# A change to a kernel

A Trainium2 kernel in Tile for eight cores. Each change is traced through the code before it is run; then its result is given, and at the end why.

## The inputs

From the reference program:

~~~python
kernel_name = 'mk_seq_preln_d1_jaxref_r8_60cff7'
_drawn_inputs = setup_float32
def setup_float32(seed: int=0):
    np.random.seed(seed)
    _w = jnp.asarray
    def _L0_attn_setup():
        import jax, jax.numpy as jnp
        import numpy as np
        D_MODEL, D_STATE, BATCH, SEQ_LEN = (128, 64, 4, 512)
        key = jax.random.key(0)
        k1, k2, k3, k4 = jax.random.split(key, 4)
        x = jax.random.normal(k1, (BATCH, SEQ_LEN, D_MODEL), dtype=jnp.float32)
        A = jax.random.normal(k2, (D_STATE, D_STATE), dtype=jnp.float32) * 0.01
        B = jax.random.normal(k3, (D_STATE, D_MODEL), dtype=jnp.float32) * 0.01
        C = jax.random.normal(k4, (D_MODEL, D_STATE), dtype=jnp.float32) * 0.01
        D = jnp.ones((D_MODEL,), dtype=jnp.float32)
        return {'x': x, 'A': A, 'B': B, 'C': C, 'D': D}
    _L0_attn_in = _L0_attn_setup()
    def _L0_ffn_setup():
        import jax, jax.numpy as jnp
        import numpy as np
        B, S, H, F, E = (1, 256, 128, 256, 8)
        def _swiglu(x, wg, wu, wd):
            return jax.nn.silu(x @ wg.T) * (x @ wu.T) @ wd.T
        key = jax.random.key(0)
        ks = jax.random.split(key, 8)
        sc = 1.0 / np.sqrt(H)
        scf = 1.0 / np.sqrt(F)
        return {'hidden_states': jax.random.normal(ks[0], (B, S, H), jnp.float32), 'gate_w': jax.random.normal(ks[1], (E, H), jnp.float32) * sc, 'shared_gate': jax.random.normal(ks[2], (F, H), jnp.float32) * sc, 'shared_up': jax.random.normal(ks[3], (F, H), jnp.float32) * sc, 'shared_down': jax.random.normal(ks[4], (H, F), jnp.float32) * scf, 'r_gate': jax.random.normal(ks[5], (E, F, H), jnp.float32) * sc, 'r_up': jax.random.normal(ks[6], (E, F, H), jnp.float32) * sc, 'r_down': jax.random.normal(ks[7], (E, H, F), jnp.float32) * scf}
    _L0_ffn_in = _L0_ffn_setup()
    _d = {'L0_attn_x': _L0_attn_in['x'], 'L0_attn_A': _L0_attn_in['A'], 'L0_attn_B': _L0_attn_in['B'], 'L0_attn_C': _L0_attn_in['C'], 'L0_attn_D': _L0_attn_in['D'], 'L0_ffn_gate_w': _L0_ffn_in['gate_w'], 'L0_ffn_shared_gate': _L0_ffn_in['shared_gate'], 'L0_ffn_shared_up': _L0_ffn_in['shared_up'], 'L0_ffn_shared_down': _L0_ffn_in['shared_down'], 'L0_ffn_r_gate': _L0_ffn_in['r_gate'], 'L0_ffn_r_up': _L0_ffn_in['r_up'], 'L0_ffn_r_down': _L0_ffn_in['r_down']}
    _x0 = _d['L0_attn_x']
    _d['L0_attn_x'] = jax.random.normal(jax.random.fold_in(jax.random.key(0), 1), (16, 512, 128), dtype=_x0.dtype)
    del _x0
    return _d
def setup_float32(seed=0):
    import zlib
    import numpy as np
    out = dict(_drawn_inputs(seed))
    spreads = {'L0_attn_D': (1.0, 0.2)}
    factors = {'L0_attn_A': 35.827, 'L0_attn_B': 4.788, 'L0_attn_C': 4.686}
    for name, (base, spread) in spreads.items():
        noise = np.random.default_rng([zlib.crc32(name.encode()), seed]).standard_normal(out[name].shape)
        drawn = base * np.exp(spread * noise) if base else spread * noise
        out[name] = jnp.asarray(drawn.astype(out[name].dtype))
    for name, factor in factors.items():
        out[name] = (out[name] * factor).astype(out[name].dtype)
    return out
def setup_inputs():
    return {k: jnp.asarray(v).astype(jnp.bfloat16) for k, v in setup_float32(0).items()}
~~~

## The kernel

This version passes the check below.

~~~python
from concourse import bass, mybir
from concourse.libnrt import (
    PhysicalAddress,
    get_dma_mask_from_physical,
    logical_to_physical_core_id,
)
BF = mybir.dt.bfloat16
F16 = mybir.dt.float16
F32 = mybir.dt.float32
I32 = mybir.dt.int32
AF = mybir.ActivationFunctionType
OP = mybir.AluOpType
AX = mybir.AxisListType
ET = mybir.EngineType
NE = 8
CAP = 64
CORES = 8
SHIFT = 319
BIG = 2048
def input_shard_spec():
    eight = ("core_a", "core_b", "hbm")
    four = ("core_b", "hbm")
    return {"L0_attn_x": (eight, None, None)} | {
        n: (four, None, None) for n in ("L0_ffn_r_gate", "L0_ffn_r_up", "L0_ffn_r_down")}
def phys_of(lg, node):
    return logical_to_physical_core_id(lg % 128, node, trn_type="TRN2")
def die_of(arm):
    rank = arm.logical % CORES
    base = arm.logical - rank
    first = rank - rank % 4
    return rank, base, first, [phys_of(base + first + i, arm.node_id_4) for i in range(4)]
def sent_by(arm):
    return sum(bin(get_dma_mask_from_physical(arm.pa.phys, to)).count("1") for to in die_of(arm)[3])
def kernel(tc, ins, outs):
    nc = tc.nc
    V, S, G, T, Y = nc.vector, nc.scalar, nc.gpsimd, nc.tensor, nc.sync
    x_in = ins["L0_attn_x"]
    out = outs[0]
    with (
        tc.sbuf_pool(name="sb", bufs=1) as sb,
        tc.tile_pool(name="psf", bufs=6, space=bass.MemoryType.PSUM) as psf,
        tc.tile_pool(name="psx", bufs=1, space=bass.MemoryType.PSUM) as psx,
        tc.sbuf_pool(name="rot", bufs=3) as rot,
    ):
        def st(name, shape, dt=BF):
            return sb.tile(shape, dt, name=name, tag=name)
        cnt = [0]
        def ps(dt=F32):
            cnt[0] += 1
            t = psf.tile([128, 512], F32, name=f"ps{cnt[0]}", tag="t")
            return t[:] if dt == F32 else t[:].bitcast(dt)
        x_sb = st("x_sb", [128, 2, 2, 2, 128])
        epst = st("epst", [128, 1], F32)
        G.memset(epst[:], 1e-5)
        warm = st("warm", [128, 1], F32)
        for k, q in ((0, Y), (1, S)):
            q.dma_start(
                out=x_sb[:, k].rearrange("p s j d -> p s (j d)"),
                in_=x_in[:, k * 256:(k + 1) * 256, :].rearrange("s (p j) d -> p s (j d)", j=2),
            )
        S.activation(warm[:], epst[:], AF.Sqrt, bias=epst[:], scale=1.0)
        own = st("own", [128, 2, 3, 256])
        for i, nm in enumerate(("L0_ffn_r_gate", "L0_ffn_r_up")):
            Y.dma_start(out=own[:, :, i], in_=ins[nm][:, :, :].rearrange("e (p j) h -> p e (j h)", j=2))
        Y.dma_start(out=own[:, :, 2], in_=ins["L0_ffn_r_down"][:, :, :].rearrange("e h f -> h e f"))
        Bn = st("Bn", [64, 128])
        Y.dma_start(out=Bn[:], in_=ins["L0_attn_B"][:, :])
        A = ins["L0_attn_A"]
        acol = st("acol", [128, 1])
        Y.dma_start(out=acol[:], in_=bass.AP(getattr(A, "tensor", A), 0, [[0, 2], [65, 64], [1, 1]]))
        Dcol = st("Dcol", [128, 1])
        Y.dma_start(out=Dcol[:], in_=ins["L0_attn_D"][:].rearrange("(p o) -> p o", o=1))
        C = ins["L0_attn_C"]
        Cn = st("Cn", [128, 128])
        Y.dma_start(out=Cn[:].rearrange("p (i c) -> p i c", i=2), in_=bass.AP(getattr(C, "tensor", C), 0, [[64, 128], [0, 2], [1, 64]]))
        gwn = st("gwn", [8, 128])
        Y.dma_start(out=gwn[:], in_=ins["L0_ffn_gate_w"][:, :])
        shr = st("shr", [128, 3, 256])
        for i, nm in enumerate(("L0_ffn_shared_gate", "L0_ffn_shared_up")):
            Y.dma_start(out=shr[:, i], in_=ins[nm][:, :].rearrange("(p j) h -> p (j h)", j=2))
        Y.dma_start(out=shr[:, 2], in_=ins["L0_ffn_shared_down"][:, :])
        mhalf = st("mhalf", [128, 4], F32)
        G.memset(mhalf[:], -0.5)
        ones = st("ones", [128, 128])
        G.memset(ones[:], 1.0)
        onesh = st("onesh", [128, 128], F16)
        G.memset(onesh[:], 1.0)
        CTb = st("CTb", [128, 2, 128])
        identb = st("identb", [128, 128], BF)
        G.affine_select(identb[:], ones[:], [[-1, 128]], OP.is_equal, 0.0, base=0, channel_multiplier=1)
        identh = st("identh", [128, 128], F16)
        G.affine_select(identh[:], onesh[:], [[-1, 128]], OP.is_equal, 0.0, base=0, channel_multiplier=1)
        us = st("us", [128, 128])
        w1 = st("w1", [128, 128])
        eoff = st("eoff", [128, 2, 8])
        ei = st("ei", [128, 2, 8], I32)
        iota = st("iota", [128, 8, CAP], F16)
        iota2 = st("iota2", [128, 8, CAP], F16)
        ioi = st("ioi", [128, 8, CAP], I32)
        npi = st("npi", [128, 1], I32)
        npm = st("npm", [128, 1], F32)
        def consts_late():
            G.memset(CTb[:], 0.0)
            G.affine_select(us[:], ones[:], [[1, 128]], OP.is_gt, 0.0, base=0, channel_multiplier=-1)
            G.affine_select(w1[:], us[:], [[-1, 128]], OP.not_equal, -float(BIG), base=0, channel_multiplier=1)
            G.iota(ei[:], [[0, 2], [256, 8]], base=0, channel_multiplier=0)
            G.tensor_copy(eoff[:], ei[:])
            G.iota(ioi[:], [[256, 8], [1, CAP]], base=-BIG, channel_multiplier=0)
            G.tensor_copy(iota[:], ioi[:])
            G.iota(npi[:], [[0, 1]], base=SHIFT, channel_multiplier=-1)
            G.tensor_copy(npm[:], npi[:])
            G.tensor_scalar(npm[64:128], npm[64:128], float(CAP - 256), None, OP.add)
        class LN:
            def __init__(self, nm, n, src, dst):
                self.n, self.src, self.dst = n, src, dst
                self.stt = st(nm + "st", [128, n, 6], F32)
                self.mv = st(nm + "mv", [128, n, 2], F32)
                self.std = st(nm + "std", [128, n], F32)
                self.rstd = st(nm + "rstd", [128, n], F32)
                self.nb = st(nm + "nb", [128, n], F32)
            def stats(self, *js):
                for j in js:
                    V.bn_stats(self.stt[:, j], self.src(j))
            def aggr(self):
                for j in range(self.n):
                    V.bn_aggr(self.mv[:, j], self.stt[:, j])
            def sqrt(self):
                S.activation(self.std[:], self.mv[:, :, 1], AF.Sqrt, bias=epst[:], scale=1.0)
            def recip(self, nb=True):
                V.reciprocal(self.rstd[:], self.std[:])
                if nb:
                    V.scalar_tensor_tensor(self.nb[:], self.mv[:, :, 0], -1.0, self.rstd[:], OP.mult, OP.mult)
            def rsqrt_pool(self):
                G.tensor_scalar(self.std[:], self.mv[:, :, 1], 1e-5, None, OP.add)
                G.tensor_tensor(self.rstd[:], self.std[:], mhalf[:, 0:self.n], OP.pow)
            def nbias_pool(self):
                G.tensor_tensor(self.nb[:], self.mv[:, :, 0], self.rstd[:], OP.mult)
                G.tensor_scalar(self.nb[:], self.nb[:], -1.0, None, OP.mult)
            def nbias(self):
                V.scalar_tensor_tensor(self.nb[:], self.mv[:, :, 0], -1.0, self.rstd[:], OP.mult, OP.mult)
            def apply(self, j, e):
                if e is S:
                    S.activation(self.dst(j), self.src(j), AF.Identity, bias=self.nb[:, j:j + 1], scale=self.rstd[:, j:j + 1])
                else:
                    e.tensor_scalar(self.dst(j), self.src(j), self.mv[:, j, 0:1], self.rstd[:, j:j + 1], OP.subtract, OP.mult)
        xn = st("xn", [128, 2, 4, 128])
        xnT = st("xnT", [128, 2, 2, 256])
        hT = st("hT", [128, 512])
        smallT = st("smallT", [128, 72])
        diagD = st("diagD", [128, 128])
        BT, gwT = smallT[:, 0:64], smallT[:, 64:72]
        X1 = [psx.tile([128, 512], F32, name=f"X1{s}", tag=f"X1{s}") for s in range(2)]
        x2n = st("x2n", [128, 2, 4, 128])
        x2nT = st("x2nT", [128, 2, 512])
        mine = [st(f"mine{i}", [128, 768]) for i in range(2)]
        Wsh = st("Wsh", [128, 768])
        WG = [st(f"WG{i}", [128, 4, 512]) for i in range(2)]
        WD = [st(f"WD{i}", [128, 4, 256]) for i in range(2)]
        def wgu(e, i, b):
            o = i * 256 + b * 128
            return Wsh[:, o:o + 128] if e == 8 else WG[e % 2][:, e // 2, o:o + 128]
        def wdn(e, b):
            o = b * 128
            return Wsh[:, 512 + o:640 + o] if e == 8 else WD[e % 2][:, e // 2, o:o + 128]
        Dc32 = st("Dc32", [128, 1], F32)
        def x1blk(k, m):
            return X1[k][:, m * 128:(m + 1) * 128]
        stp = {}
        def small_b():
            stp[0] = ps(BF)
            T.transpose(stp[0][:, 0:64], Bn[:], identb[0:64, 0:64])
        def small_b_ev():
            S.copy(BT, stp[0][:, 0:64])
        def small_d():
            G.tensor_copy(Dc32[:], Dcol[:])
            G.tensor_scalar(diagD[:], identb[:], Dc32[:, 0:1], None, OP.mult)
        def small_c():
            stp[1] = ps(BF)
            T.transpose(stp[1][:, 0:128], Cn[:], identb[:])
            T.transpose(stp[1][:, 128:136], gwn[:], identb[0:8, 0:8])
        def small_c_ev():
            S.copy(CTb[0:64, 0], stp[1][0:64, 0:128])
            S.copy(CTb[64:128, 1], stp[1][64:128, 0:128])
            S.copy(gwT, stp[1][:, 128:136])
        def x1_init(k):
            T.matmul(X1[k][:], identb[:], x_sb[:, k].rearrange("p s j d -> p (s j d)"), start=True, stop=False,
                     skip_group_check=True)
        xtp = {}
        def xn_T(k, s):
            tp = xtp[k, s] = ps(BF)
            for j in range(2):
                T.transpose(tp[:, j * 128:(j + 1) * 128], xn[:, k, 2 * s + j], identb[:])
        def xn_ev(k, s, e):
            (S.copy if e is S else V.tensor_copy)(xnT[:, k, s].rearrange("d (p j) -> d j p", j=2),
                                                  xtp[k, s][:, 0:256].rearrange("d (j p) -> d j p", j=2))
        bus = {}
        def bu(k):
            b = bus[k] = ps()
            for s in range(2):
                T.matmul(b[64 * s:64 * s + 64, 0:256], BT, xnT[:, k, s], start=True, stop=True)
        def scan(k, lo=0, hi=256):
            c = k * 256 + lo
            V.tensor_tensor_scan(hT[:, c:k * 256 + hi], acol[:, 0:1].to_broadcast([128, hi - lo]), bus[k][:, lo:hi],
                                 0.0 if c == 0 else hT[:, c - 1:c], OP.mult, OP.add)
        def dmm(k):
            for m in range(4):
                T.matmul(x1blk(k, m), xnT[:, k, m // 2].rearrange("d (p j) -> d j p", j=2)[:, m % 2], diagD[:],
                         start=False, stop=False, skip_group_check=True)
        def cmm(k):
            for j in range(2):
                T.matmul(X1[k][:].rearrange("p (s j d) -> p j s d", s=2, j=2)[:, j],
                         hT[:, k * 256:(k + 1) * 256].rearrange("c (p j) -> c j p", j=2)[:, j],
                         CTb[:], start=False, stop=False, skip_group_check=True)
        hots = st("hots", [128, 4, 2, 8])
        class R:
            def __init__(self, q):
                self.q, self.k, self.s = q, q // 2, q % 2
                self.slh = st(f"slh{q}", [128, 2], F16)
                self.slot = st(f"slot{q}", [128, 2], F32)
                self.sc = st(f"sc{q}", [128, 2], F32)
                self.oh = hots[:, q]
                self.mx = st(f"mx{q}", [128, 2], F32)
                self.th = st(f"th{q}", [128, 2], F32)
                self.srow = st(f"srow{q}", [128, 256], F16)
                self.P = st(f"P{q}", [128, 2, 8 * CAP])
                self.PT = st(f"PT{q}", [128, 4, 256])
        def x2_T(r):
            r.bank = ps()
            for j in range(2):
                T.transpose(r.bank.bitcast(BF)[:, j * 128:(j + 1) * 128], x2n[:, r.k, 2 * r.s + j], identb[:])
        def x2_ev(r, e=S):
            (S.copy if e is S else V.tensor_copy)(x2nT[:, r.k, r.s * 256:(r.s + 1) * 256], r.bank.bitcast(BF)[:, 0:256])
        def logits(r):
            for j in range(2):
                o = r.s * 256 + j * 128
                T.matmul(r.bank[:, 128 + j * 8:136 + j * 8], x2nT[:, r.k, o:o + 128], gwT, start=True, stop=True,
                         skip_group_check=True)
        def top(r):
            V.tensor_reduce(r.mx[:], r.bank[:, 128:144].rearrange("p (j e) -> p j e", j=2), AX.X, OP.max)
        def hot(r):
            V.tensor_tensor(r.oh, r.bank[:, 128:144].rearrange("p (j e) -> p j e", j=2),
                            r.mx[:].unsqueeze(2).to_broadcast([128, 2, 8]), OP.is_equal)
        def score(r):
            S.activation(r.th[:], r.mx[:], AF.Tanh, scale=0.5)
        def cums(r):
            r.cum = r.bank[:, 144:160].rearrange("p (j e) -> p j e", j=2)
            T.matmul(r.cum, identb[:], eoff[:], start=True, stop=False, skip_group_check=True)
            T.matmul(r.cum, w1[:], r.oh, start=False, stop=False, skip_group_check=True)
            T.matmul(r.cum[:, 1], ones[:], r.oh[:, 0], start=False, stop=True, skip_group_check=True)
        def slots(r):
            V.tensor_reduce(r.slot[:], r.cum, AX.X, OP.min)
        def slots_h(r, e):
            e.tensor_copy(r.slh[:], r.slot[:])
        def scores(r, e):
            e.tensor_scalar(r.sc[:], r.th[:], 0.5, 0.5, OP.mult, OP.add)
        full = st("full", [1, 1], I32)
        cnb = {}
        def counts():
            cnb[0] = ps()
            for j in range(2):
                T.matmul(cnb[0][0:1, 0:32], ones[:, 0:1], hots[:, :, j], start=(j == 0), stop=(j == 1), skip_group_check=True)
        def flag():
            V.tensor_reduce(full[:], cnb[0][0:1, 0:32], AX.X, OP.max)
        over = {}
        def load_flag():
            over["n"] = nc.values_load(full[0:1, 0:1], engines=[ET.PE, ET.DVE, ET.Activation, ET.Pool, ET.SP], min_val=0,
                                       max_val=256)
        def mkP(r, j, e=V, dst=None, iota=iota):
            e.tensor_scalar((dst or r.P)[:, j], iota[:].rearrange("p e r -> p (e r)"), r.slot[:, j:j + 1], r.sc[:, j:j + 1],
                            OP.is_equal, OP.mult)
        def srows(r, bank=None):
            r.srp = bank or ps()
            for j in range(2):
                T.matmul(r.srp[:, j * 128:(j + 1) * 128], r.slh[:, j:j + 1].to_broadcast([128, 128]), identh[:],
                         start=True, stop=True)
        def srow_ev(r):
            S.activation(r.srow[:], r.srp[:, 0:256], AF.Identity, bias=npm[:], scale=1.0)
        def mkPT(r, c, e=V, dst=None):
            e.tensor_scalar((dst or r.PT)[:, c], r.srow[:], float(512 * c - BIG + SHIFT), None, OP.is_equal)
        def idle(n):
            tp = ps()
            for _ in range(n):
                T.matmul(tp[:, 0:128], ones[:], ones[:], start=True, stop=True)
        wtp = {}
        def w_T(src, w):
            tp = wtp[w] = ps(BF)
            for i in range(2):
                for j in range(2):
                    o = i * 256 + j * 128
                    T.transpose(tp[:, o:o + 128], src[:, i, j * 128:(j + 1) * 128], identb[:])
            for j in range(2):
                o = 512 + j * 128
                T.transpose(tp[:, o:o + 128], src[:, 2].rearrange("d (q j) -> d j q", j=2)[:, j], identb[:])
        def w_ev(w, dst, lo, hi, e=S):
            (S.copy if e is S else V.tensor_copy)(dst[:, lo:hi], wtp[w][:, lo:hi])
        def share(W, lo, sem):
            for arm in tc.SwitchCoreId([ET.Pool], n=512):
                rank, base, first, peers = die_of(arm)
                for i in range(2):
                    for n in (1, 2, 3, 0):
                        to = peers[(rank + n) % 4]
                        pa = PhysicalAddress.from_phys(to)
                        cc.remote_dma(W[i][:, rank - first], mine[i][:, lo:lo + W[i].shape[2]], remote_sem=cc.sems[sem],
                                      pid=pa.pnc, routing_id=pa.rid, local_sem=cc.sems[6],
                                      dma_engine_mask=get_dma_mask_from_physical(arm.pa.phys, to))
                cc.wait_inc(cc.sems[sem], 2 * sent_by(arm), acquire=[w[:] for w in W])
        recv = [st(f"recv{q}", [128, 8, 256]) for q in range(4)]
        class F:
            o, bank, bank2, bank3, part = "", None, None, None, 4
            def __init__(self, q):
                self.q, self.k, self.s = q, q // 2, q % 2
                self.gu, self.rg, self.ra, self.yps = {}, {}, {}, {}
                self.P, self.PT = r[q].P, r[q].PT
        def gather(f, j):
            if j == 0:
                f.gp = f.bank or ps()
            T.matmul(f.gp, x2n[:, f.k, f.s * 2 + j], f.P[:, j], start=(j == 0), stop=(j == 1))
        def gather_ev(f):
            f.xs = rot.tile([128, 8 * CAP], BF, name=f"xs{f.q}", tag="xs" + f.o, bufs=4)
            S.copy(f.xs[:], f.gp)
        def sh_mm(f):
            f.sp = [ps(), ps()]
            for i in range(2):
                for b in range(2):
                    T.matmul(f.sp[i][:, b * 256:(b + 1) * 256], wgu(8, i, b),
                             x2nT[:, f.k, f.s * 256:(f.s + 1) * 256], start=True, stop=True)
        def sh_silu(f):
            f.sg = rot.tile([128, 512], BF, name=f"sg{f.q}", tag="sg", bufs=2)
            S.activation(f.sg[:], f.sp[0], AF.Silu)
        def sh_mul(f):
            f.sa = rot.tile([128, 512], BF, name=f"sa{f.q}", tag="sa", bufs=2)
            V.tensor_tensor(f.sa[:], f.sg[:], f.sp[1], OP.mult)
        def sh_dn(f):
            for j in range(2):
                for b in range(2):
                    T.matmul(x1blk(f.k, f.s * 2 + j), f.sa[:, b * 256 + j * 128:b * 256 + (j + 1) * 128], wdn(8, b),
                             start=False, stop=False, skip_group_check=True)
        def gu_mm(f, h, i):
            f.gu[h, i] = (f.bank if i == 0 else f.bank3) or ps()
            for e4 in range(4):
                e = 4 * h + e4
                for b in range(2):
                    o = (e4 * 2 + b) * CAP
                    T.matmul(f.gu[h, i][:, o:o + CAP], wgu(e, i, b), f.xs[:, e * CAP:(e + 1) * CAP], start=True, stop=True)
        def silu_table():
            S.activation(warm[:], epst[:], AF.Silu)
        def gu_silu(f, h):
            f.rg[h] = rot.tile([128, 512], BF, name=f"rg{f.q}{h}", tag="rg" + f.o, bufs=16)
            S.activation(f.rg[h][:], f.gu[h, 0], AF.Silu)
        def gu_mul(f, h):
            f.ra[h] = rot.tile([128, 512], BF, name=f"ra{f.q}{h}", tag="ra" + f.o, bufs=16)
            V.tensor_tensor(f.ra[h][:], f.rg[h][:], f.gu[h, 1], OP.mult)
        def dn_mm(f, h):
            if h == 0 or f.part == 2:
                f.yp = f.bank2 or ps()
            for c in (2 * h, 2 * h + 1):
                for b in range(2):
                    for e2 in range(2):
                        o = ((c % 2 * 2 + e2) * 2 + b) * CAP
                        T.matmul(f.yp[64 * e2:64 * e2 + 64, c * 128:(c + 1) * 128], f.ra[h][:, o:o + CAP],
                                 wdn(2 * c + e2, b), start=(b == 0), stop=(b == 1), skip_group_check=True)
            f.yps[2 * h // f.part] = f.yp
        def y_ev(f, h=0):
            if h == 0:
                f.y = rot.tile([128, 512], BF, name=f"y{f.q}", tag="y" + f.o, bufs=4)
            lo, hi = h * f.part * 128, (h + 1) * f.part * 128
            S.copy(f.y[:, lo:hi], f.yps[h][:, lo:hi])
        def ungather(f, h=0):
            for c in range(h * f.part, (h + 1) * f.part):
                for j in range(2):
                    T.matmul(x1blk(f.k, f.s * 2 + j), f.PT[:, c, j * 128:(j + 1) * 128], f.y[:, c * 128:(c + 1) * 128],
                             start=False, stop=(c == 3), skip_group_check=True)
        def fin(f):
            S.copy(recv[f.q][:, 0], X1[f.k][:, f.s * 256:(f.s + 1) * 256])
        def overflow():
            banks = ps(), ps(), ps()
            V.tensor_copy(iota2[:], iota[:])
            with tc.For_i(0, 256 // CAP - 1, 1):
                V.tensor_scalar(iota2[:], iota2[:], float(CAP), None, OP.add)
                for q in range(4):
                    V.tensor_scalar(r[q].srow[:], r[q].srow[:], -float(CAP), None, OP.add)
                    f = F(q)
                    f.o, f.q = "o", f"o{q}"
                    f.bank, f.bank2, f.bank3 = banks
                    f.P = rot.tile([128, 2, 8 * CAP], BF, name=f"Po{q}", tag="Po", bufs=1)
                    f.PT = rot.tile([128, 4, 256], BF, name=f"PTo{q}", tag="PTo", bufs=1)
                    for j in range(2):
                        mkP(r[q], j, V, f.P, iota2)
                    for c in range(4):
                        mkPT(r[q], c, V, f.PT)
                    for j in range(2):
                        gather(f, j)
                    gather_ev(f)
                    for h in range(2):
                        for i in range(2):
                            gu_mm(f, h, i)
                        gu_silu(f, h)
                        gu_mul(f, h)
                        dn_mm(f, h)
                    y_ev(f)
                    ungather(f)
        l1 = [LN(f"l1{k}", 4, lambda m, k=k: x_sb[:, k, m // 2, m % 2], lambda m, k=k: xn[:, k, m]) for k in range(2)]
        l2 = [LN(f"l2{q}", 2, lambda j, q=q: x1blk(q // 2, q % 2 * 2 + j), lambda j, q=q: x2n[:, q // 2, q % 2 * 2 + j])
              for q in range(4)]
        r = [R(q) for q in range(4)]
        f = [F(q) for q in range(4)]
        f[3].part = 2
        with tc.collective(replica_groups=[list(range(8))], shared_outs=[r[:] for r in recv] + [w[:] for w in WG + WD], sems=8) as cc:
            with tc.manual_schedule(engines={ET.PE, ET.DVE, ET.Activation, ET.Pool}):
                idle(12)
                consts_late()
                x1_init(0)
                l1[0].stats(0, 1, 2, 3)
                x1_init(1)
                l1[0].aggr()
                l1[1].stats(2, 3)
                w_T(own[:, 1], 1)
                l1[0].sqrt()
                l1[0].recip(False)
                l1[0].nbias()
                l1[0].apply(2, V)
                small_b()
                w_T(own[:, 0], 0)
                l1[0].apply(3, S)
                l1[0].apply(0, V)
                l1[0].apply(1, V)
                small_b_ev()
                w_ev(1, mine[1], 0, 512, S)
                small_d()
                l1[1].stats(0, 1)
                xn_T(0, 1)
                xn_T(0, 0)
                l1[1].aggr()
                idle(2)
                xn_ev(0, 1, S)
                xn_ev(0, 0, V)
                small_c()
                l1[1].sqrt()
                idle(2)
                w_ev(0, mine[0], 512, 768, V)
                w_ev(1, mine[1], 512, 768, S)
                bu(0)
                l1[1].recip(False)
                small_c_ev()
                dmm(0)
                l1[1].nbias()
                l1[1].apply(0, G)
                scan(0)
                idle(3)
                l1[1].apply(1, S)
                w_T(shr, 2)
                w_ev(0, mine[0], 0, 512, S)
                l1[1].apply(3, V)
                l1[1].apply(2, V)
                cmm(0)
                w_ev(2, Wsh, 512, 768, V)
                w_ev(2, Wsh, 0, 512, S)
                xn_T(1, 0)
                share(WG, 0, 4)
                xn_T(1, 1)
                l2[0].stats(0, 1)
                idle(10)
                xn_ev(1, 0, S)
                l2[0].aggr()
                xn_ev(1, 1, S)
                share(WD, 512, 5)
                l2[1].stats(0, 1)
                l2[0].sqrt()
                bu(1)
                silu_table()
                l2[1].aggr()
                dmm(1)
                l2[0].recip(False)
                l2[1].rsqrt_pool()
                l2[0].apply(1, V)
                idle(10)
                l2[0].apply(0, V)
                scan(1, 0, 128)
                x2_T(r[0])
                idle(7)
                l2[0].nbias()
                scan(1, 128, 256)
                x2_ev(r[0], S)
                l2[1].nbias_pool()
                l2[1].apply(1, V)
                logits(r[0])
                cmm(1)
                top(r[0])
                l2[1].apply(0, S)
                sh_mm(f[0])
                hot(r[0])
                l2[2].stats(0, 1)
                score(r[0])
                x2_T(r[1])
                scores(r[0], G)
                l2[2].aggr()
                cums(r[0])
                l2[3].stats(0, 1)
                idle(5)
                x2_ev(r[1], S)
                l2[2].rsqrt_pool()
                sh_silu(f[0])
                slots(r[0])
                l2[3].aggr()
                logits(r[1])
                sh_mm(f[1])
                mkP(r[0], 0, V)
                mkP(r[0], 1, V)
                gather(f[0], 0)
                sh_mul(f[0])
                sh_silu(f[1])
                slots_h(r[0], G)
                gather(f[0], 1)
                l2[2].nbias_pool()
                idle(2)
                top(r[1])
                gather_ev(f[0])
                l2[3].rsqrt_pool()
                hot(r[1])
                srows(r[0])
                l2[2].apply(0, V)
                sh_dn(f[0])
                score(r[1])
                sh_mul(f[1])
                srow_ev(r[0])
                cums(r[1])
                gu_mm(f[0], 1, 0)
                l2[2].apply(1, S)
                gu_mm(f[0], 0, 1)
                slots(r[1])
                scores(r[1], V)
                gu_mm(f[0], 0, 0)
                gu_silu(f[0], 1)
                slots_h(r[1], V)
                mkP(r[1], 0, V)
                mkPT(r[0], 1, G)
                gu_mm(f[0], 1, 1)
                mkP(r[1], 1, V)
                gu_silu(f[0], 0)
                x2_T(r[2])
                gather(f[1], 0)
                gu_mul(f[0], 1)
                mkPT(r[0], 2, G)
                x2_ev(r[2], S)
                gather(f[1], 1)
                sh_dn(f[1])
                gu_mul(f[0], 0)
                gather_ev(f[1])
                logits(r[2])
                sh_mm(f[2])
                mkPT(r[0], 3, G)
                top(r[2])
                gu_mm(f[1], 0, 0)
                hot(r[2])
                score(r[2])
                l2[3].apply(0, V)
                sh_silu(f[2])
                dn_mm(f[0], 0)
                scores(r[2], V)
                mkPT(r[0], 0, G)
                l2[3].apply(1, V)
                dn_mm(f[0], 1)
                gu_silu(f[1], 0)
                sh_mul(f[2])
                cums(r[2])
                gu_mm(f[1], 1, 0)
                y_ev(f[0])
                l2[3].nbias_pool()
                gu_mm(f[1], 0, 1)
                slots(r[2])
                mkP(r[2], 1, V)
                gu_silu(f[1], 1)
                x2_T(r[3])
                ungather(f[0])
                gu_mul(f[1], 0)
                sh_dn(f[2])
                x2_ev(r[3], V)
                fin(f[0])
                gu_mm(f[1], 1, 1)
                slots_h(r[2], V)
                mkP(r[2], 0, V)
                logits(r[3])
                srows(r[2])
                srows(r[1])
                top(r[3])
                gather(f[2], 0)
                srow_ev(r[2])
                hot(r[3])
                gu_mul(f[1], 1)
                gather(f[2], 1)
                srow_ev(r[1])
                cums(r[3])
                counts()
                mkPT(r[2], 0, V)
                dn_mm(f[1], 0)
                gather_ev(f[2])
                mkPT(r[2], 1, V)
                mkPT(r[1], 0, G)
                mkPT(r[2], 3, V)
                dn_mm(f[1], 1)
                mkPT(r[1], 2, V)
                score(r[3])
                flag()
                mkPT(r[1], 3, V)
                gu_mm(f[2], 0, 1)
                slots(r[3])
                mkPT(r[2], 2, V)
                y_ev(f[1])
                scores(r[3], V)
                gu_mm(f[2], 0, 0)
                mkPT(r[1], 1, G)
                slots_h(r[3], V)
                mkP(r[3], 0, V)
                gu_mm(f[2], 1, 1)
                mkP(r[3], 1, V)
                gu_silu(f[2], 0)
                gu_mm(f[2], 1, 0)
                gather(f[3], 0)
                gu_silu(f[2], 1)
                gather(f[3], 1)
                gu_mul(f[2], 0)
                ungather(f[1])
                gather_ev(f[3])
                gu_mul(f[2], 1)
                dn_mm(f[2], 0)
                fin(f[1])
                gu_mm(f[3], 0, 0)
                dn_mm(f[2], 1)
                gu_silu(f[3], 0)
                gu_mm(f[3], 1, 0)
                srows(r[3])
                y_ev(f[2])
                gu_mm(f[3], 0, 1)
                gu_mm(f[3], 1, 1)
                gu_silu(f[3], 1)
                gu_mul(f[3], 0)
                ungather(f[2])
                srow_ev(r[3])
                gu_mul(f[3], 1)
                sh_mm(f[3])
                fin(f[2])
                dn_mm(f[3], 0)
                mkPT(r[3], 2, V)
                sh_silu(f[3])
                mkPT(r[3], 0, V)
                mkPT(r[3], 1, V)
                dn_mm(f[3], 1)
                mkPT(r[3], 3, V)
                y_ev(f[3], 0)
                sh_mul(f[3])
                y_ev(f[3], 1)
                ungather(f[3], 0)
                ungather(f[3], 1)
                sh_dn(f[3])
                fin(f[3])
            def deliver():
                for arm in tc.SwitchCoreId([ET.Pool, ET.SP], n=512):
                    rank = arm.logical % CORES
                    base = arm.logical - rank
                    node = arm.node_id_4
                    dst = phys_of(base, node)
                    cc.wait_inc(cc.sems[6], 4 * sent_by(arm), acquire_for_writing=[m[:] for m in mine], block_collective=True)
                    if rank:
                        pa = PhysicalAddress.from_phys(dst)
                        mask = get_dma_mask_from_physical(arm.pa.phys, dst)
                        for q in (0, 1, 2, 3):
                            cc.remote_dma(recv[q][:, rank], recv[q][:, 0], remote_sem=cc.sems[7 if q == 3 and rank > 3 else q],
                                          pid=pa.pnc, routing_id=pa.rid, dma_engine_mask=mask)
                    else:
                        lanes = [0] + [bin(get_dma_mask_from_physical(phys_of(base + c, node), dst)).count("1")
                                       for c in range(1, CORES)]
                        ov = out[:, :, :].rearrange("(r s) (k p j) d -> k s p r (j d)", s=2, k=2, j=2)
                        for q in (0, 1, 2, 3):
                            for n, (lo, hi) in enumerate([(0, 4), (4, 8)] if q == 3 else [(0, 8)]):
                                cc.wait_inc(cc.sems[7 if n else q], sum(lanes[lo:hi]), acquire=[recv[q][:, max(lo, 1):hi]])
                                Y.dma_start(out=ov[q // 2, q % 2][:, lo:hi], in_=recv[q][:, lo:hi])
            load_flag()
            with tc.If(over["n"] > CAP) as more:
                overflow()
                for q in range(4):
                    S.copy(recv[q][:, 0], X1[q // 2][:, q % 2 * 256:(q % 2 + 1) * 256])
                deliver()
            with more.Else():
                deliver()
~~~

## The check

Each version is built for the chip and then run in the instruction-level simulator with its race detector on. The run must end, and the outputs must be finite and agree with the reference within bounds. A version can fail by a data race, a semaphore race, a deadlock, NaN or inf, wrong values, a read of memory that it has not written, or a refusal by the build. The simulator fills memory that was never written with NaN and refuses most reads of bytes that still belong to an earlier tile. Tile gives a tile its slot at its first write; tiles of one tag take their slots in the order in which the code first writes them, while other ready work may be reordered; a deadlock over slots is found when the kernel is built.

## Change 1, to the kernel above

~~~diff
--- before.py
+++ after.py
@@ -414,105 +414,102 @@
                 x1_init(1)
                 l1[0].aggr()
                 l1[1].stats(2, 3)
-                w_T(own[:, 1], 1)
+                w_T(own[:, 0], 0)
                 l1[0].sqrt()
                 l1[0].recip(False)
                 l1[0].nbias()
                 l1[0].apply(2, V)
                 small_b()
-                w_T(own[:, 0], 0)
+                w_T(own[:, 1], 1)
                 l1[0].apply(3, S)
                 l1[0].apply(0, V)
-                l1[0].apply(1, V)
+                l1[1].stats(0, 1)
+                l1[0].apply(1, S)
+                small_d()
+                xn_T(0, 1)
+                l1[1].aggr()
                 small_b_ev()
+                xn_T(0, 0)
+                xn_ev(0, 1, V)
+                l1[1].sqrt()
+                small_c()
+                xn_ev(0, 0, S)
+                idle(3)
+                l1[1].recip(False)
                 w_ev(1, mine[1], 0, 512, S)
-                small_d()
-                l1[1].stats(0, 1)
-                xn_T(0, 1)
-                xn_T(0, 0)
-                l1[1].aggr()
+                l1[1].apply(1, V)
+                l1[1].apply(0, G)
+                bu(0)
+                l1[1].apply(2, V)
+                dmm(0)
+                small_c_ev()
+                l1[1].nbias()
+                scan(0)
                 idle(2)
-                xn_ev(0, 1, S)
-                xn_ev(0, 0, V)
-                small_c()
-                l1[1].sqrt()
-                idle(2)
+                w_ev(0, mine[0], 0, 512, S)
+                xn_T(1, 0)
+                w_ev(1, mine[1], 512, 768, V)
+                cmm(0)
+                xn_ev(1, 0, S)
                 w_ev(0, mine[0], 512, 768, V)
-                w_ev(1, mine[1], 512, 768, S)
-                bu(0)
-                l1[1].recip(False)
-                small_c_ev()
-                dmm(0)
-                l1[1].nbias()
-                l1[1].apply(0, G)
-                scan(0)
-                idle(3)
-                l1[1].apply(1, S)
+                share(WG, 0, 4)
                 w_T(shr, 2)
-                w_ev(0, mine[0], 0, 512, S)
-                l1[1].apply(3, V)
-                l1[1].apply(2, V)
-                cmm(0)
-                w_ev(2, Wsh, 512, 768, V)
-                w_ev(2, Wsh, 0, 512, S)
-                xn_T(1, 0)
-                share(WG, 0, 4)
+                l1[1].apply(3, S)
+                l2[0].stats(0, 1)
+                share(WD, 512, 5)
+                l2[0].aggr()
                 xn_T(1, 1)
-                l2[0].stats(0, 1)
-                idle(10)
-                xn_ev(1, 0, S)
-                l2[0].aggr()
-                xn_ev(1, 1, S)
-                share(WD, 512, 5)
+                w_ev(2, Wsh, 512, 768, S)
+                idle(9)
                 l2[1].stats(0, 1)
                 l2[0].sqrt()
+                xn_ev(1, 1, S)
+                l2[0].recip(False)
+                l2[1].aggr()
+                silu_table()
+                l2[0].apply(0, V)
                 bu(1)
-                silu_table()
-                l2[1].aggr()
+                l2[1].rsqrt_pool()
                 dmm(1)
-                l2[0].recip(False)
-                l2[1].rsqrt_pool()
                 l2[0].apply(1, V)
-                idle(10)
-                l2[0].apply(0, V)
+                l2[0].nbias()
                 scan(1, 0, 128)
                 x2_T(r[0])
-                idle(7)
-                l2[0].nbias()
+                idle(8)
                 scan(1, 128, 256)
                 x2_ev(r[0], S)
+                w_ev(2, Wsh, 0, 512, S)
                 l2[1].nbias_pool()
-                l2[1].apply(1, V)
+                l2[1].apply(0, V)
                 logits(r[0])
                 cmm(1)
                 top(r[0])
-                l2[1].apply(0, S)
+                l2[1].apply(1, S)
+                hot(r[0])
                 sh_mm(f[0])
-                hot(r[0])
                 l2[2].stats(0, 1)
                 score(r[0])
+                l2[2].aggr()
                 x2_T(r[1])
                 scores(r[0], G)
-                l2[2].aggr()
+                l2[3].stats(0, 1)
                 cums(r[0])
-                l2[3].stats(0, 1)
+                l2[2].rsqrt_pool()
                 idle(5)
                 x2_ev(r[1], S)
-                l2[2].rsqrt_pool()
-                sh_silu(f[0])
                 slots(r[0])
                 l2[3].aggr()
+                sh_silu(f[0])
+                mkP(r[0], 0, V)
                 logits(r[1])
                 sh_mm(f[1])
-                mkP(r[0], 0, V)
                 mkP(r[0], 1, V)
+                sh_mul(f[0])
                 gather(f[0], 0)
-                sh_mul(f[0])
+                slots_h(r[0], G)
                 sh_silu(f[1])
-                slots_h(r[0], G)
                 gather(f[0], 1)
                 l2[2].nbias_pool()
-                idle(2)
                 top(r[1])
                 gather_ev(f[0])
                 l2[3].rsqrt_pool()
@@ -520,138 +517,138 @@
                 srows(r[0])
                 l2[2].apply(0, V)
                 sh_dn(f[0])
+                sh_mul(f[1])
                 score(r[1])
-                sh_mul(f[1])
+                cums(r[1])
                 srow_ev(r[0])
-                cums(r[1])
-                gu_mm(f[0], 1, 0)
+                gu_mm(f[0], 0, 0)
+                gu_mm(f[0], 0, 1)
                 l2[2].apply(1, S)
-                gu_mm(f[0], 0, 1)
                 slots(r[1])
                 scores(r[1], V)
-                gu_mm(f[0], 0, 0)
-                gu_silu(f[0], 1)
+                gu_mm(f[0], 1, 0)
                 slots_h(r[1], V)
+                gu_silu(f[0], 0)
                 mkP(r[1], 0, V)
-                mkPT(r[0], 1, G)
+                mkPT(r[0], 0, G)
+                x2_T(r[2])
                 gu_mm(f[0], 1, 1)
                 mkP(r[1], 1, V)
-                gu_silu(f[0], 0)
-                x2_T(r[2])
+                gu_silu(f[0], 1)
                 gather(f[1], 0)
+                gu_mul(f[0], 0)
+                mkPT(r[0], 3, G)
+                gather(f[1], 1)
+                x2_ev(r[2], S)
+                sh_dn(f[1])
                 gu_mul(f[0], 1)
-                mkPT(r[0], 2, G)
-                x2_ev(r[2], S)
-                gather(f[1], 1)
-                sh_dn(f[1])
-                gu_mul(f[0], 0)
                 gather_ev(f[1])
                 logits(r[2])
                 sh_mm(f[2])
-                mkPT(r[0], 3, G)
+                mkPT(r[0], 2, G)
                 top(r[2])
+                l2[3].apply(1, V)
                 gu_mm(f[1], 0, 0)
+                score(r[2])
+                sh_silu(f[2])
                 hot(r[2])
-                score(r[2])
-                l2[3].apply(0, V)
-                sh_silu(f[2])
                 dn_mm(f[0], 0)
                 scores(r[2], V)
-                mkPT(r[0], 0, G)
-                l2[3].apply(1, V)
+                l2[3].apply(0, V)
+                mkPT(r[0], 1, G)
                 dn_mm(f[0], 1)
                 gu_silu(f[1], 0)
                 sh_mul(f[2])
                 cums(r[2])
+                y_ev(f[0])
+                x2_T(r[3])
+                l2[3].nbias_pool()
                 gu_mm(f[1], 1, 0)
-                y_ev(f[0])
-                l2[3].nbias_pool()
-                gu_mm(f[1], 0, 1)
                 slots(r[2])
+                mkP(r[2], 0, V)
+                sh_dn(f[2])
+                x2_ev(r[3], S)
+                gu_mm(f[1], 1, 1)
+                gu_silu(f[1], 1)
+                slots_h(r[2], V)
                 mkP(r[2], 1, V)
-                gu_silu(f[1], 1)
-                x2_T(r[3])
-                ungather(f[0])
-                gu_mul(f[1], 0)
-                sh_dn(f[2])
-                x2_ev(r[3], V)
-                fin(f[0])
-                gu_mm(f[1], 1, 1)
-                slots_h(r[2], V)
-                mkP(r[2], 0, V)
                 logits(r[3])
                 srows(r[2])
+                gather(f[2], 0)
+                top(r[3])
+                gu_mul(f[1], 1)
+                score(r[3])
+                gather(f[2], 1)
+                srow_ev(r[2])
+                ungather(f[0])
+                scores(r[3], V)
+                gather_ev(f[2])
+                hot(r[3])
+                mkPT(r[2], 1, V)
+                mkPT(r[2], 0, V)
+                cums(r[3])
+                mkPT(r[2], 2, V)
+                counts()
+                fin(f[0])
+                gu_mm(f[1], 0, 1)
+                mkPT(r[2], 3, V)
+                slots(r[3])
+                flag()
+                gu_mm(f[2], 0, 0)
+                mkP(r[3], 1, V)
+                gu_mm(f[2], 0, 1)
+                mkP(r[3], 0, V)
+                gu_silu(f[2], 0)
+                gu_mm(f[2], 1, 1)
+                gu_mul(f[1], 0)
+                gu_mm(f[2], 1, 0)
                 srows(r[1])
-                top(r[3])
-                gather(f[2], 0)
-                srow_ev(r[2])
-                hot(r[3])
-                gu_mul(f[1], 1)
-                gather(f[2], 1)
-                srow_ev(r[1])
-                cums(r[3])
-                counts()
-                mkPT(r[2], 0, V)
-                dn_mm(f[1], 0)
-                gather_ev(f[2])
-                mkPT(r[2], 1, V)
-                mkPT(r[1], 0, G)
-                mkPT(r[2], 3, V)
-                dn_mm(f[1], 1)
-                mkPT(r[1], 2, V)
-                score(r[3])
-                flag()
-                mkPT(r[1], 3, V)
-                gu_mm(f[2], 0, 1)
-                slots(r[3])
-                mkPT(r[2], 2, V)
-                y_ev(f[1])
-                scores(r[3], V)
-                gu_mm(f[2], 0, 0)
-                mkPT(r[1], 1, G)
-                slots_h(r[3], V)
-                mkP(r[3], 0, V)
-                gu_mm(f[2], 1, 1)
-                mkP(r[3], 1, V)
-                gu_silu(f[2], 0)
-                gu_mm(f[2], 1, 0)
                 gather(f[3], 0)
                 gu_silu(f[2], 1)
+                gu_mul(f[2], 0)
                 gather(f[3], 1)
-                gu_mul(f[2], 0)
+                srow_ev(r[1])
+                dn_mm(f[1], 0)
+                gu_mul(f[2], 1)
+                gather_ev(f[3])
+                dn_mm(f[1], 1)
+                mkPT(r[1], 0, G)
+                dn_mm(f[2], 0)
+                mkPT(r[1], 2, V)
+                mkPT(r[1], 3, V)
+                y_ev(f[1])
+                dn_mm(f[2], 1)
+                mkPT(r[1], 1, V)
+                slots_h(r[3], V)
+                gu_mm(f[3], 0, 0)
+                y_ev(f[2])
                 ungather(f[1])
-                gather_ev(f[3])
-                gu_mul(f[2], 1)
-                dn_mm(f[2], 0)
-                fin(f[1])
-                gu_mm(f[3], 0, 0)
-                dn_mm(f[2], 1)
                 gu_silu(f[3], 0)
                 gu_mm(f[3], 1, 0)
+                fin(f[1])
+                gu_mm(f[3], 0, 1)
+                gu_silu(f[3], 1)
+                sh_mm(f[3])
+                gu_mul(f[3], 0)
+                gu_mm(f[3], 1, 1)
+                sh_silu(f[3])
+                ungather(f[2])
+                gu_mul(f[3], 1)
                 srows(r[3])
-                y_ev(f[2])
-                gu_mm(f[3], 0, 1)
-                gu_mm(f[3], 1, 1)
-                gu_silu(f[3], 1)
-                gu_mul(f[3], 0)
-                ungather(f[2])
+                dn_mm(f[3], 0)
+                fin(f[2])
+                sh_mul(f[3])
                 srow_ev(r[3])
-                gu_mul(f[3], 1)
-                sh_mm(f[3])
-                fin(f[2])
-                dn_mm(f[3], 0)
+                dn_mm(f[3], 1)
+                y_ev(f[3], 0)
+                mkPT(r[3], 1, V)
+                sh_dn(f[3])
+                y_ev(f[3], 1)
+                mkPT(r[3], 0, V)
+                mkPT(r[3], 3, V)
                 mkPT(r[3], 2, V)
-                sh_silu(f[3])
-                mkPT(r[3], 0, V)
-                mkPT(r[3], 1, V)
-                dn_mm(f[3], 1)
-                mkPT(r[3], 3, V)
-                y_ev(f[3], 0)
-                sh_mul(f[3])
-                y_ev(f[3], 1)
                 ungather(f[3], 0)
                 ungather(f[3], 1)
-                sh_dn(f[3])
                 fin(f[3])
             def deliver():
                 for arm in tc.SwitchCoreId([ET.Pool, ET.SP], n=512):
@@ -670,10 +667,14 @@
                         lanes = [0] + [bin(get_dma_mask_from_physical(phys_of(base + c, node), dst)).count("1")
                                        for c in range(1, CORES)]
                         ov = out[:, :, :].rearrange("(r s) (k p j) d -> k s p r (j d)", s=2, k=2, j=2)
-                        for q in (0, 1, 2, 3):
-                            for n, (lo, hi) in enumerate([(0, 4), (4, 8)] if q == 3 else [(0, 8)]):
-                                cc.wait_inc(cc.sems[7 if n else q], sum(lanes[lo:hi]), acquire=[recv[q][:, max(lo, 1):hi]])
-                                Y.dma_start(out=ov[q // 2, q % 2][:, lo:hi], in_=recv[q][:, lo:hi])
+                        with tc.manual_schedule(engines={ET.SP}):
+                            for q, cuts in zip((0, 1, 2, 3), ((0, 2, 4, 8), (0, 4, 8), (0, 4, 8), (0, 1, 4, 8))):
+                                if q < 3:
+                                    cc.wait_inc(cc.sems[q], sum(lanes), acquire=[recv[q][:, 1:]])
+                                for lo, hi in zip(cuts, cuts[1:]):
+                                    if q == 3 and lo:
+                                        cc.wait_inc(cc.sems[7 if lo == 4 else q], sum(lanes[lo:hi]), acquire=[recv[q][:, lo:hi]])
+                                    Y.dma_start(out=ov[q // 2, q % 2][:, lo:hi], in_=recv[q][:, lo:hi])
             load_flag()
             with tc.If(over["n"] > CAP) as more:
                 overflow()
~~~

### Trace

1. Hunks in order.
- Prologue: `w_T(own[:, 0], 0)` and `w_T(own[:, 1], 1)` swap. `l1[0].apply(1)` goes V to S. The `xn_T`, `xn_ev`, `bu`, `dmm`, `cmm`, `w_ev`, `share` and `idle` calls are reordered, touching tag `t`, `mine`, `Wsh`, `xnT` and X1.
- Middle: `l2[0]`/`l2[1]` apply order changes, with `l2[1].apply(1, S)`. `w_ev(2, Wsh, 0, 512, S)` moves later.
- FFN body: `gu_mm`, `gu_silu`, `mkP`, `mkPT`, `srows`, `ungather`, `counts` and `sh_dn` are reordered. `x2_ev(r[3])` goes V to S.
- `deliver`: the output DMAs are cut as (0,2,4,8), (0,4,8), (0,4,8), (0,1,4,8) inside `manual_schedule(engines={ET.SP})`. Waits use sems 0-3 and 7.

2. Layer norm 1 operands. `l1[1].stats(2, 3)` and the moved `stats(0, 1)` both precede `l1[1].aggr()`. `l1[0].apply(1, S)` reads `nb`, written by `l1[0].nbias()` above it. `l1[1].apply(3, S)` also reads `nb`, and `l1[1].nbias()` comes earlier. The V and Pool applies read only `mv` and `rstd`. Pool reads `x_sb`, which is SBUF, so it never touches PSUM.

3. Transposes against applies. `xn_T(0,1)` reads blocks 2 and 3, and `xn_T(0,0)` reads blocks 0 and 1; all four applies stand above. `xn_T(1,0)` needs blocks 0 (G) and 1 (V), both above. `xn_T(1,1)` needs 2 (V) and 3 (S), both above. `bu(0)` follows `small_b_ev` and both `xn_ev(0, ...)`. `dmm(0)` follows `small_d`. `cmm(0)` follows `small_c_ev` and `scan(0)`. `bu(1)` follows `xn_ev(1,1,S)`.

4. Do the tag `t` slots run out? There are 6 banks plus two for X1, which makes 8. Tiles are numbered in `ps()` order: 1 idle, 2 wtp0, 3 small_b, 4 wtp1, 5 xn_T(0,1); `small_b_ev` frees 3; then 6 is xn_T(0,0). Live are 2, 4, 5, 6. `xn_ev(0,1)` frees 5, 7 is small_c, `xn_ev(0,0)` frees 6, 8 is idle. Tile 9 is bu(0), with 2, 4, 7, 9 live. Then 7 and 9 go, idle takes 10, and xn_T(1,0) takes 11 beside 2 and 4. The `w_ev` calls free 4 and 2.
Strict rotation would make tile 8 wait for tile 2, whose readers come later. In the passing order too, tile 2 (wtp1) still has `w_ev(1, ..., 512, 768, S)` ahead when its tile 8 (`small_c`) is written. Release from a free pool is likely what the printed code relies on, and the live count decides.

5. Middle trips. 12 is w_T(shr), 13 xn_T(1,1), 14 idle, 15 bu(1), 16 the r0 bank and 17 idle: at most four live (12, 15, 16, 17). sh_mm(f0) takes 18 and 19, r1 takes 20, idle takes 21: five live (16, 18, 19, 20, 21). `slots(r[0])` and `sh_silu(f[0])` free 16 and 18 before sh_mm(f1) takes 22 and 23, leaving 19, 20, 22, 23. `sh_mul(f[0])` frees 19, and gather(f0) makes four. The first gu_mm calls, 26 to 28, see r1's bank freed by `slots(r[1])`. x2_T(r2) and gu_mm(f0,1,1) make four. gather(f1) enters after `gu_silu(f[0], 1)`, again four.

6. Late trips. At sh_mm(f2) plus gu_mm(f1,0,0) live are the r2 bank, two sh banks and one gu bank: four. After `counts()`, the r3 and count banks are released by `slots(r[3])` and `flag()`. Then gu(f1,0,1), gu(f2,0,0) and gu(f2,0,1) are live; `gu_silu(f[2], 0)` frees one and `gu_mul(f[1], 0)` another. The peak is gu(f2,0,1), gu(f2,1,1), gu(f2,1,0), srows(r1) and gather(f3): five. Both releases of f1's half 0 precede `dn_mm(f[1], 0)`. At the end, sh_mm(f3) adds two to gu(f3,0,1), since `gu_silu(f[3], 1)` freed the other; then gu(f3,1,1) makes four. f3 has `part = 2`, so two yp banks join the srows bank and sh bank 1. Six is never exceeded, and each releasing reader precedes the next allocation that could need it.

7. Is each FFN product complete before use? mkPT columns: r0 gets 0, 3, 2, 1 before `ungather(f[0])`; r1 gets 0, 2, 3, 1 before `ungather(f[1])`; r2 gets 1, 0, 2, 3; r3 gets 1, 0, 3, 2. mkP(r3) is 1 then 0, both after `slots(r[3])` and `scores(r[3], V)`. `slots_h(r[1], V)`, `slots_h(r[2], V)` and `slots_h(r[3], V)` each precede their `srows`. `gu_mul(f[1], 1)` runs before `gu_mul(f[1], 0)`, and `dn_mm(f[1], ...)` follows both. All four `hot` calls precede `counts()`. `w_ev(2, Wsh, 0, 512, S)` still precedes `sh_mm(f[0])`.

8. PSUM bits. Could a moved matmul with start=True clear a running sum? The Trainium skill's PSUM page says start clears bits over the whole bank on the quadrants written. X1 gets start only in `x1_init`; every later writer has `start=False`. In each r bank, `cums` issues its three matmuls together after the logits starts. Gather pairs straddle other calls, but those write other tiles. `sh_dn(f[3])` now precedes `ungather`, so the stop flag falls on the last c==3 matmul. The sum is the same set of terms.

9. X1 reads before overwrite. `sh_dn(f[0])` adds to X1[0] after the stats and applies of l2[0] and l2[1]. `sh_dn(f[2])` follows l2[2] applies and both `l2[3].apply` calls. `fin(f[0])` follows `sh_dn(f[0])` and `ungather(f[0])`. `l2[1].apply(1, S)` reads `nb` from `nbias_pool` above it.

10. `share`. The four `w_ev` calls to `mine` all precede `share(WG, 0, 4)`. Pool then waits for peers, but nothing needed for a peer's send sits behind that wait: `l1[1].apply(0, G)` and `small_d` are earlier. No cross-core cycle arises.

11. `deliver`, rank 0. q=0: one wait on sems[0] for `sum(lanes)` acquires `recv[0][:, 1:]`, then come DMAs 0:2, 2:4, 4:8. q=1 and q=2 are alike with two DMAs. q=3: DMA 0:1 issues with no remote wait. Does it read remote bytes? Row 0 is written only by local `fin(f[3])` or the copy after overflow, a tracked dependency; senders write `recv[q][:, rank]` with rank ≥ 1. Then sems[3] waits `sum(lanes[1:4])`. lanes[0] is 0, so this equals the old `lanes[0:4]`. sems[7] waits `sum(lanes[4:8])`, matching `7 if q == 3 and rank > 3`. Each semaphore has one wait for its full total. The cuts cover 0..8 once, so output writes are disjoint.

12. The nested `manual_schedule` for SP inside an arm fixes only program order. The waits stand before their DMAs, and q order follows the senders' order. How the builder treats that nesting is not printed.

13. Forecast: no step leads to a failure. The riskiest new access is the unwaited DMA of `recv[3][:, 0:1]`, closed by `fin(f[3])` as its only writer on the normal path. The slot order peaks at five of six. Residual risk is the SP nesting. The version is expected to pass.

Verdict before the run: it passes the check (chance of passing: 88 in 100).

### Result

The version passed the check.

## Why change 1 passed

A near version failed with a semaphore race:

~~~text
concourse.bass_interp.WorkerRaceCondition: Worker process crashed during simulation: 1 (exit code 1)
Worker 1 raised bass_rust.SemaphoreRace: SP (I-38627) waits for semaphore $101 collective_0_88 >= 16, which can be met by core 4 (I-14211) (incremented it to 8), core 7 (I-14206) (incremented it to 16) and also by core 3 (I-14254) (incremented it to 56): on hardware the wait may pass after either.
~~~

From that version to this one:

~~~diff
--- before.py
+++ after.py
@@ -670,8 +670,9 @@
                         with tc.manual_schedule(engines={ET.SP}):
                             for q, cuts in zip((0, 1, 2, 3), ((0, 2, 4, 8), (0, 4, 8), (0, 4, 8), (0, 1, 4, 8))):
+                                if q < 3:
+                                    cc.wait_inc(cc.sems[q], sum(lanes), acquire=[recv[q][:, 1:]])
                                 for lo, hi in zip(cuts, cuts[1:]):
-                                    if hi > 1:
-                                        far = q == 3 and lo == 4
-                                        cc.wait_inc(cc.sems[7 if far else q], sum(lanes[lo:hi]), acquire=[recv[q][:, max(lo, 1):hi]])
+                                    if q == 3 and lo:
+                                        cc.wait_inc(cc.sems[7 if lo == 4 else q], sum(lanes[lo:hi]), acquire=[recv[q][:, lo:hi]])
                                     Y.dma_start(out=ov[q // 2, q % 2][:, lo:hi], in_=recv[q][:, lo:hi])
             load_flag()
~~~

The easiest place to break is rank 0's `deliver`, where the new cuts split each output store while all seven senders increment one semaphore for q 0 to 2. `if q < 3: cc.wait_inc(cc.sems[q], sum(lanes), acquire=[recv[q][:, 1:]])` keeps it right. One announcement covers the full total, so only all increments together meet it, whatever their arrival order, and every later DMA reading rows from 1 on depends on it. For q=3 the partial counts are safe because the senders are split: ranks 1 to 3 use `sems[3]`, ranks 4 to 7 use `sems[7]`, and each count is complete for its semaphore. DMA 0:1 reads only locally written bytes.

The near version announced `sum(lanes[lo:hi])` per cut on the same `sems[q]`. Its message shows SP waiting for >= 16 on one collective semaphore, with cores 4 and 7 raising it to 8 and 16, and core 3 raising it to 56. A count of 16 therefore does not say whose rows landed. The message does not name the slot, but cores 3 and 4 both raise this semaphore, which the code allows only for q 0 to 2: for q=3 core 3 raises `sems[3]` and core 4 raises `sems[7]`. The q=3 waits are also the same in both versions. The rule behind the message: a wait that different increments can meet is a race when an increment that it did not count is ordered neither after the wait nor after the increments that it counted.

On a chip. No chip run of this version is shown, and a pass in the simulator leaves that open.

The trace in hindsight. The forecast was right. Step 11 decided it: "Each semaphore has one wait for its full total".
Step 10's "Pool then waits for peers" does not hold of the `cc.wait_inc` in `share`: it has no `block_collective=True`, so it executes nothing itself, and later uses of WG or WD wait for the count.
Step 5 is false in "26 to 28, see r1's bank freed": `slots(r[1])` stands after tile 27, so only 28 does.
Step 6 is false in "gu(f3,1,1) makes four": `gu_mul(f[3], 0)` comes first, giving three. Its "two yp banks join the srows bank and sh bank 1" is false too: `sh_mul(f[3])` and `srow_ev(r[3])` precede the second. The peak stays five.
Step 12's nesting doubt, which rested on unprinted builder code, is settled by the pass.

To carry over. When a receive is cut into pieces that wait separately, check that every count announced on a semaphore is the full total of the cores incrementing it, or that each increment it leaves out is ordered after the wait or after the increments it counts; otherwise a partial count needs its own semaphore for exactly those senders.
